# A change to a kernel

A Trainium2 kernel in raw Bass. Each change is traced through the code before it is run; then its result is given, and at the end why.

## The inputs

From the reference program:

~~~python
kernel_name = 'mk_hybrid_d1_jaxref_r4_fc7ed8'
~~~

The reference program's inputs, by name, type and shape:

~~~text
L0_attn_a_query: float32 [2, 1024, 512]
L0_attn_a_Wq: float32 [512, 512]
L0_attn_a_Wk: float32 [512, 512]
L0_attn_a_Wv: float32 [512, 512]
L0_attn_a_Wout: float32 [512, 512]
L0_attn_a_lambda_q1: float32 [16]
L0_attn_a_lambda_k1: float32 [16]
L0_attn_a_lambda_q2: float32 [16]
L0_attn_a_lambda_k2: float32 [16]
L0_attn_a_rms_weight: float32 [32]
L0_attn_b_ln_w: float32 [512]
L0_attn_b_ln_b: float32 [512]
L0_attn_b_W_in: float32 [512, 1536]
L0_attn_b_b_in: float32 [1536]
L0_attn_b_W_out: float32 [512, 512]
L0_attn_b_b_out: float32 [512]
L0_ffn_router_w: float32 [8, 512]
L0_ffn_down_w: float32 [8, 16, 512]
L0_ffn_up_w: float32 [8, 512, 16]
~~~

## The kernel

This version passes the check below. Parts that the changes do not touch are left out, as marked.

~~~python
from contextlib import ExitStack
import numpy as np
import concourse.bass as bass
from concourse import mybir
F32 = mybir.dt.float32
BF16 = mybir.dt.bfloat16
F32R = mybir.dt.float32r
ALU = mybir.AluOpType
ACT = mybir.ActivationFunctionType
AX = mybir.AxisListType
B, T, E = 2, 1024, 512
P = 128
NT = B * T // P
TB = T // P
KC = E // P
H = 16
D = E // H // 2
GH = 4
G = H // GH
NP = 2 * GH
HALF = T // 2
NX, IX = 8, 16
NROPE = E // 2
# ... lines 24 to 29 left out
class Step:
# ... lines 31 to 36 left out
    def times(self, per, add=0):
# ... lines 38 to 43 left out
    def slot(self):
        return self.c % self.stride
    def round(self, per, add=0):
# ... lines 47 to 67 left out
class Chain:
    def __init__(self, eng, sem, step, per, mark=None):
        self.eng, self.sem, self.step, self.per, self.n, self.mark = eng, sem, step, per, 0, mark
    def link(self, ins):
        self.n += 1
        ins.then_inc(self.sem, 1)
        value = self.step.times(self.per, self.n)
        if self.mark:
            wait_alone(self.eng, self.sem, value, self.mark)
        else:
            self.eng.wait_ge(self.sem, value)
# ... lines 79 to 83 left out
def shape_constants():
    f = np.float32
    bf = mybir.dt.np(BF16)
    inv = (f(1.0) / f(10000.0) ** (np.arange(0, D, 2, dtype=f) / f(D))).astype(f)
    ang = np.outer(np.arange(T, dtype=f), inv).astype(f)
    sign = np.where(np.arange(P) % 2 == 0, -1.0, 1.0).astype(f)
    rows = (np.arange(P) % D) // 2
    cos_a = np.cos(ang).astype(f).T[rows]
    sin_a = np.sin(ang).astype(f).T[rows] * sign[:, None]
    inv_b = (f(1.0) / f(10000.0) ** (np.arange(0, NROPE, 2, dtype=f) / f(NROPE))).astype(f)
    ang_b = np.repeat((np.arange(T, dtype=f)[:, None] * inv_b[None, :]).astype(f), 2, axis=-1)
    sgn = np.where(np.arange(NROPE) % 2 == 0, -1.0, 1.0).astype(f)
    rope_b = np.concatenate([np.cos(ang_b), np.sin(ang_b) * sgn], axis=1).astype(f)
    filt = np.exp(-0.5 * (np.linspace(0.0, 1.0, T // 2 + 1) / 0.15) ** 2)
    taps = np.fft.irfft(filt, n=T)
    u = np.arange(P + 2 * BAND)[None, :] - BAND - np.arange(P)[:, None]
    near = np.where(np.abs(u) <= BAND, taps[u % T], 0.0).astype(f)
    u = np.arange(3 * HALF)[None, :] - np.arange(P)[:, None]
    dist = np.minimum(u % T, (-u) % T)
    far = np.where(dist > BAND, taps[u % T], 0.0).astype(bf)
# ... lines 104 to 106 left out
    mask_t = np.ascontiguousarray(mask_s.T)
    heads = (i[:, None] // (2 * D) == i[None, :] // (2 * D)).astype(f) / (2 * D)
    tri = (np.arange(NX)[None, :] < np.arange(NX)[:, None]).astype(f).reshape(1, NX * NX)
    tri = np.broadcast_to(tri, (P, NX * NX)).copy()
    return {
        "c_cos": cos_a, "c_sin": sin_a, "c_rope": rope_b, "c_near": near, "c_far": far, "c_ident": ident,
# ... lines 113 to 118 stand in the diff
            return ctx.enter_context(nc.sbuf_tensor(name, shape, dt))
        def sem(name):
            return ctx.enter_context(nc.semaphore("a_" + name))
        self.cos, self.sin = sb("cos", [P, T]), sb("sin", [P, T])
        self.near = sb("near", [P, P + 2 * BAND])
        self.far = sb("far", [P, 3 * HALF], BF16)
        self.identb = sb("identb", [P, P], BF16)
# ... lines 126 to 133 stand in the diff
                         (self.headsum, "c_heads")):
            eng.dma_start(dst[:], a[src]).then_inc(self.s_const, 16)
        for n, name in enumerate(("lambda_q1", "lambda_k1", "lambda_q2", "lambda_k2")):
            eng.dma_start(self.lam_in[:, n], a[name].rearrange("(o d) -> o d", o=1).broadcast_to([P, D]))\
                .then_inc(self.s_const, 16)
def build(nc, a, out):
# ... lines 140 to 142 left out
    piece_scr = nc.dram_tensor("piece_scratch", (B * G, 2, 3, P, T), BF16, kind="Internal").ap()
    att_scr = nc.dram_tensor("att_scratch", (B * G, P, T), F32, kind="Internal").ap()
    qt_scr = nc.dram_tensor("qt_scratch", (NT, P, KC, P), F32, kind="Internal").ap()
    res_scr = nc.dram_tensor("res_scratch", (NT, P, E), F32, kind="Internal").ap()
    with ExitStack() as outer:
        s_ahead = outer.enter_context(nc.semaphore("ahead"))
        ident = outer.enter_context(nc.sbuf_tensor("ident", [P, P], F32))
        raws = outer.enter_context(nc.sbuf_tensor("raws", [P, 2 * G, T], F32))
# ... lines 151 to 156 left out
        with ExitStack() as ctx:
            early = Early(nc, ctx)
            normalise(nc, a, x_tiles, v_scr, piece_scr, ident, raws, early)
            attention(nc, a, v_scr, piece_scr, att_scr, ident, raws, win, wo, small, s_ahead, early)
        with ExitStack() as ctx:
            def sb(name, shape, dt=F32):
                return ctx.enter_context(nc.sbuf_tensor(name, shape, dt))
            w = dict(
                **small, ident=ident, tri=sb("tri", [P, NX, NX]), win=win, wo=wo,
                down=sb("down", [P, KC, NX * IX + NX]), up=sb("up", [P, E]), bout=sb("bout", [P, E]),
                wab=place[:, 0:B * KC * E].rearrange("p (b c e) -> p b c e", b=B, c=KC),
                wout=place[:, B * KC * E:(B + 1) * KC * E].rearrange("p (c e) -> p c e", c=KC),
                res=place[:, 3 * KC * E:3 * KC * E + R * E].rearrange("p (r e) -> p r e", r=R),
# ... lines 170 to 172 left out
def normalise(nc, a, x_tiles, v_scr, piece_scr, ident, raws, early):
    R, RX, RT, RB = 4, 8, 2, 4
# ... lines 175 to 178 left out
    with ExitStack() as ctx:
        def sb(name, shape, dt=F32):
            return ctx.enter_context(nc.sbuf_tensor("n_" + name, shape, dt))
        def sem(name):
            return ctx.enter_context(nc.semaphore("n_" + name))
# ... lines 184 to 197 left out
        tp = [ctx.enter_context(nc.psum_tensor(f"n_tp{i}", [P, E], F32)) for i in range(RT)]
        vp = [ctx.enter_context(nc.psum_tensor(f"n_vp{i}", [P, E], F32)) for i in range(RT)]
        pj = [ctx.enter_context(nc.psum_tensor(f"n_pj{i}", [P, HALF], F32)) for i in range(RB)]
# ... lines 201 to 203 left out
        s_stat, s_rstd, s_xn = sem("stat"), sem("rstd"), sem("xn")
# ... lines 205 to 209 left out
        def half(h):
            return slice(h * HALF, (h + 1) * HALF)
# ... lines 212 to 233 left out
        def _(sp):
            def load_x(t):
                if t >= R:
                    sp.wait_ge(s_xn, t - R + 1)
                sp.dma_start(x[:, t % R], x_tiles[t]).then_inc(s_x[t % R], 16)
            def load_w(n):
                sp.dma_start(stage[n], a[("Wv", "Wq", "Wk")[n]].rearrange("(c p) n -> p c n", p=P))\
                    .then_inc(s_win[n], 16)
            load_x(0)
            sp.dma_start(ident[:], a["c_ident"]).then_inc(s_ident, 16)
# ... lines 244 to 247 left out
            for s in range(1, NT + 6):
# ... lines 249 to 255 left out
                elif s == 3:
                    early.load_constants(sp, a)
                for p in turned_in(s - 1):
                    g, w, h, _ = projection(p)
                    sp.wait_ge(s_turn, turn_steps["least", p])
                    sp.dma_start(piece_scr[g, w, :, :, half(h)].rearrange("r p t -> p r t"), pieces[:, p % RB])\
# ... lines 262 to 267 stand in the diff
            def turn(p):
                raw, r = projection(p)[3], rot[:, p % RB]
                dve.wait_ge(s_raw, p + 1)
# ... lines 271 to 275 left out
                if p == 0:
                    dve.wait_ge(early.s_const, 16 * 12)
                    dve.wait_ge(s_wl, 3 * KC)
                h = projection(p)[2]
                vec.tensor_tensor(r, raw, early.cos[:, half(h)], ALU.mult).then_inc(s_turn, 1)
                dve.wait_ge(s_turn, turn_steps["swap", p])
                vec.tensor_tensor(swapped[:], swapped[:], early.sin[:, half(h)], ALU.mult).then_inc(s_turn, 1)
# ... lines 283 to 297 left out
            for s in range(NT + 6):
# ... lines 299 to 305 left out
                if 0 <= t < NT:
                    dve.wait_ge(s_rstd, 2 * t + 3)
# ... lines 308 to 316 left out
                if 0 <= t < NT:
                    dve.wait_ge(s_xth, t + 1)
                    if t >= RX:
                        dve.wait_ge(s_vp, t - RX + 1)
                        dve.wait_ge(s_pj, 2 * G * ((t - RX) // QUARTER + 1))
# ... lines 322 to 330 left out
                if s in WEIGHT_AT:
                    low_weight(WEIGHT_AT.index(s))
        @block.gpsimd
        def _(pool):
            nc.gpsimd.memset(mhalf[:], -0.5).then_inc(s_rstd, 1)
            pool.wait_ge(s_rstd, 1)
            for t in range(NT):
                pool.wait_ge(s_stat, 2 * t + 2)
                if t >= R:
                    pool.wait_ge(s_xn, t - R + 1)
# ... lines 341 to 346 stand in the diff
            def project(p):
                g, w, h, _ = projection(p)
                q = p // (2 * G)
# ... lines 350 to 354 left out
                rows = slice(g % G * P, (g % G + 1) * P)
                for c in range(KC):
                    for n, (w_, x_) in enumerate(((wh, xth), (wh, xtl), (wl, xth))):
                        mm = nc.tensor.matmul(pj[p % RB][:], w_[w + 1][:, c, rows], x_[:, c, cols],
                                              start=(c == 0 and n == 0), stop=(c == KC - 1 and n == 2))
                mm.then_inc(s_pj, 1)
            for s in range(NT + 6):
                t = s - 2
                if 0 <= t < NT:
# ... lines 364 to 366 left out
                    for c in range(KC):
                        mm = nc.tensor.transpose(tp[t % RT][:, c * P:(c + 1) * P], xn[:, t % R, c * P:(c + 1) * P],
                                                 ident[:])
                    mm.then_inc(s_tp, 1)
                t = s - 3
                if 0 <= t < NT:
# ... lines 373 to 376 left out
                    for c in range(KC):
                        if t == 0:
                            pe.wait_ge(s_wl, c + 1)
                        for n, (x_, w_) in enumerate(((xth, wh), (xtl, wh), (xth, wl))):
                            mm = nc.tensor.matmul(vp[t % RT][:], x_[:, c, x0:x0 + P], w_[0][:, c],
                                                  start=(c == 0 and n == 0), stop=(c == KC - 1 and n == 2))
                    mm.then_inc(s_vp, 1)
# ... lines 384 to 443 left out
RING = 3
SLOTS = 3
NPLAIN = 3
BANDS = ((0, 16, 32, 48, 64, 80), (64, 80, 96, 16, 32, 48))
PIECE = ((0, 1, 0, 2, 1, 0), (0, 0, 1, 0, 1, 2))
COARSE = (slice(0, 3 * D), slice(64, 64 + 3 * D))
SHIFT = (slice(6 * D, 6 * D + 2), slice(0, 2))
WIDE = SHIFT[0].stop
# ... lines 452 to 462 left out
RU, PU = row_steps(), prob_steps()
# ... lines 464 to 478 left out
PLAIN = [v for v in range(NV) if v not in BASES]
ADDED = {v: (b, SUMS[b][0]) for b in SUMS for v in SUMS[b][1]}
# ... lines 481 to 533 left out
    for first, _, name in sorted(wanted):
# ... lines 535 to 557 left out
def attention(nc, a, v_scr, piece_scr, att_scr, ident, raws, win, wo, small, s_ahead, early):
    NG = B * G
# ... lines 560 to 563 left out
    order = {name: k + 1 for k, name in enumerate(uses)}
# ... lines 565 to 569 left out
    place = {u[:3]: k for k, u in reversed(list(enumerate(UNITS)))}
# ... lines 571 to 575 left out
    with ExitStack() as ctx:
        def sb(name, shape, dt=F32):
            return ctx.enter_context(nc.sbuf_tensor(name, shape, dt))
        def sem(name):
            return ctx.enter_context(nc.semaphore(name))
        cos, sin, near, far, headsum, lam_in = (early.cos, early.sin, early.near, early.far, early.headsum,
                                                early.lam_in)
        identb, mask_s, mask_t = early.identb, early.mask_s, early.mask_t
        vg = sb("vg", [P, 2, TB, P])
        swapped, rot = sb("swapped", [P, T]), sb("rot", [P, T])
        pieces = sb("pieces", [P, 2, 3, T], BF16)
        ones = sb("ones", [P, 2 * D])
# ... lines 588 to 594 stand in the diff
        shp = sb("shp", [P, TB, 2, WIDE], BF16)
        rden = sb("rden", [P, 2, HALF])
        oT = sb("oT", [P, T])
        onat = sb("onat", [P, TB, P])
        onb = sb("onb", [P, TB, P], BF16)
        y = sb("y", [P, T])
        sq = sb("sq", [P, T])
        rs = onat[:].rearrange("p j c -> p (j c)")
        newton = onb[:].rearrange("p j c -> p (j c)").bitcast(F32)
        c15 = sb("c15", [P, 1])
        num = sb("num", [P, 2, HALF])
        score = [ctx.enter_context(nc.psum_tensor(f"score{i}", [P, 2, HALF], F32)) for i in range(RING)]
        acc = ctx.enter_context(nc.psum_tensor("acc", [P, HALF], F32))
        misc = ctx.enter_context(nc.psum_tensor("misc", [P, HALF], F32))
        miscb = misc[:].bitcast(BF16)
        s_lam = sem("a_lam")
        s_vg = [sem(f"a_vg{i}") for i in range(2)]
        s_unit, s_max, s_exp = sem("a_unit"), sem("a_max"), sem("a_exp")
# ... lines 613 to 630 stand in the diff
            if v in BASES:
                return base[:, BASES.index(v)]
            return plain[:, (n * len(PLAIN) + PLAIN.index(v)) % NPLAIN]
# ... lines 634 to 636 left out
        def added(engine, n, v):
            return n * len(ADDS[engine]) + ADDS[engine].index(v) + 1
        def rows_done(n, u):
# ... lines 640 to 654 stand in the diff
                if g >= 2:
                    sp.wait_ge(s_pv, 2 * NV * (g - 1))
                b8 = g // G * TB
                if g == 0:
                    for s_vout in early.s_vout:
                        sp.wait_ge(s_vout, 16 * NT // len(early.s_vout))
                sp.dma_start(vg[:, g % 2], v_scr[b8:b8 + TB, :, (g % G) * P:(g % G + 1) * P]
                             .rearrange("s p e -> p s e")).then_inc(s_vg[g % 2], 16)
# ... lines 663 to 674 stand in the diff
                sp.wait_ge(s_swap, 2 * G)
                sp.wait_ge(s_cosm, 2 * G)
                for c in range(KC):
                    sp.dma_start(win[c], a["W_in"].rearrange("(c p) n -> c p n", p=P)[c]).then_inc(s_ahead, 16)
                sp.dma_start(wo, a["Wout"].rearrange("(c p) n -> p c n", p=P)).then_inc(s_ahead, 16)
                for n in range(GH):
                    sp.dma_start(small["rms"][n * 2 * D:(n + 1) * 2 * D],
                                 a["rms_weight"].rearrange("(p o) -> p o", o=1)).then_inc(s_ahead, 16)
                for name, src in (("lnw", "ln_w"), ("lnb", "ln_b")):
                    sp.dma_start(small[name][:], a[src].rearrange("(c p) -> p c", p=P),
                                 allow_slow_non_contiguous=True).then_inc(s_ahead, 16)
            for n in range(SETS):
# ... lines 687 to 690 left out
                if n + 2 < SETS:
                    stack(n + 2)
# ... lines 693 to 697 left out
            sp.wait_ge(s_attdma, 16 * NG)
            sp.wait_ge(s_ahead, 16 * (KC + 1 + GH + 2))
        @block.tensor
        def _(pe):
# ... lines 702 to 704 left out
            def lowpass(name, g, h, parts):
                if 0 in parts:
                    take((name, g, h))
                if name == "turn":
                    pe.wait_ge(s_out, 4 * g + 4)
                    for i in range(4):
                        j = 4 * h + i
                        mm = nc.tensor.transpose(misc[:, i * P:(i + 1) * P], oT[:, j * P:(j + 1) * P], ident[:])
                elif name == "low":
# ... lines 714 to 721 left out
                    for n, (j, col, t0, cnt) in enumerate(win):
                        if 2 in parts:
                            mm = nc.tensor.matmul(misc[:, t0:t0 + cnt], onat[:, j], near[:, col:col + cnt],
                                                  start=False, stop=True, skip_group_check=True)
                else:
                    pe.wait_ge(s_sq, 4 * g + 2 * h + 2)
                    mm = nc.tensor.matmul(misc[:], headsum[:], sq[:, half(h)], start=True, stop=True)
                if PARTS.get(name, 1) - 1 in parts:
                    mm.then_inc(s_misc, 1)
            def denominators(n, h):
                take(("den", n, h))
                for v in TERMS[h]:
                    t0 = first_query(v)
# ... lines 735 to 737 left out
                    for head in range(GH):
                        mm = nc.tensor.matmul(misc[head * 2 * D:(head + 1) * 2 * D, t0:HALF], ones[:],
                                              tile_of(n, v)[:, head, t0:HALF], start=(v == TERMS[h][0]),
                                              stop=(v == TERMS[h][-1]), skip_group_check=True)
                mm.then_inc(s_misc, 1)
            def shifts(n, h):
                take(("shift", n, h))
                pe.wait_ge(s_sh, 2 * n + h + 1)
                for x in range(2):
                    for i in range(TB // 2):
                        c = x * HALF + i * P
                        mm = nc.tensor.transpose(miscb[0:WIDE, c:c + P], shp[:, h * TB // 2 + i, x], identb[:])
                mm.then_inc(s_misc, 1)
            def slot_free(k):
                if k >= RING:
                    kind, count = done[k - RING]
                    pe.wait_ge(s_max if kind == "rows" else s_exp, count)
            def rows(n, u):
                k = place["rows", n, u]
                i, heads = RU[u]
                width = (i + 1) * P
                if width <= HALF:
                    slot_free(k)
                    each = len(heads) // 2
                    banks = [score[k % RING][:, odd, 0:each * width].rearrange("p (a s) -> p a s", a=each)
                             for odd in range(2)]
# ... lines 764 to 771 stand in the diff
                        mm = nc.tensor.matmul(banks[odd][:, :, i * P:width], identb[:], mask, start=False, stop=True,
                                              skip_group_check=True)
                    mm.then_inc(s_unit, 1)
                    return
                for odd in range(2):
                    slot_free(k + odd)
                for c0, c1 in ((0, HALF), (HALF, width)):
# ... lines 779 to 786 stand in the diff
                                     start=False, stop=True, skip_group_check=True).then_inc(s_unit, 1)
            def probs(n, m):
                h, j, first = PU[m]
                k = place["probs", n, m]
                slot_free(k)
                t0 = max(j * P - h * HALF, 0)
# ... lines 793 to 800 stand in the diff
                        mm = nc.tensor.matmul(score[k % RING][:, x, t0:t0 + P], identb[:], mask_t[:], start=False,
                                              stop=True, skip_group_check=True)
                mm.then_inc(s_unit, 1)
            def values(n, v):
# ... lines 805 to 807 left out
                t0 = first_query(v)
                if j == 0 and q >= 1:
                    pe.wait_ge(s_acc, q)
                for head in range(GH):
                    x = slice(head * 2 * D, (head + 1) * 2 * D)
                    mm = nc.tensor.matmul(acc[x, t0:HALF], vg[:, n // 2 % 2, j, x], tile_of(n, v)[:, head, t0:HALF],
                                          start=(j == 0), stop=(j == (h + 1) * TB // 2 - 1), skip_group_check=True)
                mm.then_inc(s_pv, 1)
            for kind, x, u in EVENTS:
                if kind == "rows":
                    if u == 0:
                        pe.wait_ge(s_stack[x % SLOTS], 384 * (x // SLOTS + 1))
                    rows(x, u)
# ... lines 821 to 827 stand in the diff
                        pe.wait_ge(s_sheven, 2 * x + 2)
                        pe.wait_ge(s_shodd, 2 * x + 2)
                    probs(x, u)
# ... lines 831 to 842 left out
        def _(dve):
            def add(n, v):
                b, t0 = ADDED[v][0], first_query(v)
# ... lines 846 to 849 left out
                total = tile_of(n, b)[:, :, t0:HALF]
                nc.vector.tensor_tensor(total, total, tile_of(n, v)[:, :, t0:HALF], ALU.add).then_inc(s_add["dve"], 1)
            def swap(g, w):
                r = 2 * (g - G) + w
# ... lines 854 to 856 left out
                    .then_inc(s_swap, 1)
            def square(g, h):
                dve.wait_ge(s_misc, order["square", g, h])
# ... lines 860 to 866 stand in the diff
                dve.sem_inc(s_mread, 1)
            def maxima(n, u):
                i, heads = RU[u]
                width = (i + 1) * P
# ... lines 871 to 873 left out
                for odd in range(fills("rows", u)):
                    bank = score[(k + odd) % RING]
                    dve.wait_ge(s_unit, k + odd + 1)
                    if width > HALF:
                        dst = nm[:, i, heads[odd]:heads[odd] + 1]
                        src = bank[:].rearrange("p (o b) s -> p o (b s)", o=1)[:, :, 0:width]
                        out = dst.rearrange("p (a o) -> p a o", o=1)
                    elif len(heads) == 2:
                        src = bank[:, :, 0:width]
                        out = nm[:, i, heads[0]:heads[1] + 1].rearrange("p (a o) -> p a o", o=1)
                    else:
                        src = bank[:, :, 0:2 * width].rearrange("p b (x s) -> p b x s", x=2)
                        out = nm[:, i].rearrange("p (x b o) -> p b x o", b=2, o=1)
                    nc.vector.tensor_reduce(out, src, AX.X, ALU.max, negate=True).then_inc(s_max, 1)
# ... lines 888 to 916 left out
            for h in range(2):
# ... lines 918 to 921 left out
                r = rs[:, half(h)]
                ch.link(nc.vector.tensor_tensor(newton[:], r, r, ALU.mult))
                ch.link(nc.vector.tensor_tensor(newton[:], newton[:], sq[:, half(h)], ALU.mult))
                ch.link(nc.vector.scalar_tensor_tensor(newton[:], newton[:], 1.5, r, ALU.add, ALU.mult))
                nc.vector.tensor_tensor(y[:, half(h)], y[:, half(h)], newton[:], ALU.mult).then_inc(s_att, 1)
                dve.wait_ge(s_att, 2 * g + h + 1)
# ... lines 928 to 934 stand in the diff
                    act.wait_ge(s_att, 2 * g)
                src = misc[:].rearrange("p (j c) -> p j c", j=4)
                nc.scalar.copy(onat[:, 4 * h:4 * h + 4], src).then_inc(s_nat, 1)
                nc.scalar.copy(onb[:, 4 * h:4 * h + 4], src).then_inc(s_nat, 1)
                act.wait_ge(s_nat, 4 * g + 2 * h + 2)
# ... lines 940 to 946 stand in the diff
                if g >= 1:
                    act.wait_ge(s_attdma, 16 * g)
                    act.wait_ge(s_att, 2 * g - 1 + h)
                nc.scalar.copy(y[:, half(h)], misc[:]).then_inc(s_sq, 1)
                nc.scalar.activation(sq[:, half(h)], misc[:], ACT.Square).then_inc(s_sq, 1)
                act.wait_ge(s_sq, 4 * g + 2 * h + 2)
                act.sem_inc(s_mread, 1)
            def root(g, h):
# ... lines 955 to 957 left out
                r = rs[:, half(h)]
                nc.scalar.activation(r, sq[:, half(h)], ACT.Ln, scale=-2.0).then_inc(s_rs, 1)
                act.wait_ge(s_rs, 4 * g + 2 * h + 1)
                nc.scalar.activation(r, r, ACT.Exp, scale=-0.5).then_inc(s_rs, 1)
            def numerator(n, h):
                q = 2 * n + h
                act.wait_ge(s_pv, n * NV + (NV if h else NV // 3))
                if q >= 2:
                    act.wait_ge(s_out, q - 1)
# ... lines 967 to 970 left out
                else:
                    nc.scalar.copy(num[:, h], acc[:]).then_inc(s_acc, 1)
            def norm(n, h):
                q = 2 * n + h
                act.wait_ge(s_misc, order["den", n, h])
                if q >= 2:
                    act.wait_ge(s_out, q - 1)
# ... lines 978 to 980 left out
            def cast(g, w, part):
                act.wait_ge(s_rot, 12 * (g - G) + 6 * w + 2 + 2 * part)
                if part == 0 and g > G:
                    act.wait_ge(s_piece[w], 16 * (g - G))
                nc.scalar.copy(pieces[:, w, part], rot[:]).then_inc(s_rot, 1)
            def prob_of(n, m):
                h, _, first = PU[m]
                v, k, t0 = m // 2, place["probs", n, m], first_query(m // 2)
# ... lines 989 to 992 left out
                else:
                    before = n * len(PLAIN) + PLAIN.index(v) - NPLAIN
# ... lines 995 to 1032 left out
        def _(pool):
            def rotate(g, w, part):
                ch = Chain(pool, s_rot, Step(None, g - G, 2), 12)
                ch.n = 6 * w + (0, 3, 5)[part]
                if part == 0:
                    pool.wait_ge(s_swap, 2 * (g - G) + w + 1)
                    nc.gpsimd.tensor_tensor(rot[:], raws[:, 2 * (g - G) + w], cos[:], ALU.mult).then_inc(s_cosm, 1)
                    ch.link(nc.gpsimd.tensor_tensor(swapped[:], swapped[:], sin[:], ALU.mult))
                    pool.wait_ge(s_cosm, 2 * (g - G) + w + 1)
                    ch.link(nc.gpsimd.tensor_tensor(rot[:], rot[:], swapped[:], ALU.add))
                elif part == 1:
                    pool.wait_ge(s_rot, 12 * (g - G) + ch.n)
                    ch.link(nc.gpsimd.tensor_tensor(rot[:], rot[:], pieces[:, w, 0], ALU.subtract))
                else:
                    pool.wait_ge(s_rot, 12 * (g - G) + ch.n)
                    ch.link(nc.gpsimd.tensor_tensor(pieces[:, w, 2], rot[:], pieces[:, w, 1], ALU.subtract))
                    pieces_out(g, w)
            def add(n, v):
                b, t0 = ADDED[v][0], first_query(v)
# ... lines 1052 to 1058 left out
            def pieces_out(g, w):
                pool.dma_start(piece_scr[g, w].rearrange("p r t -> r p t"), pieces[:, w]).then_inc(s_piece[w], 16)
            def shift_pieces(n, h):
# ... lines 1062 to 1066 left out
                hi, lo = (shp[:, c, :, SHIFT[0].start + s::-SHIFT[0].start] for s in range(2))
# ... lines 1068 to 1070 left out
            def output(n, h):
# ... lines 1072 to 1074 left out
                if n % 2 == 0:
                    if g > 0:
                        pool.wait_ge(s_misc, order["turn", g - 1, h])
                    nc.gpsimd.tensor_tensor(oT[:, half(h)], num[:, h], rden[:, h], ALU.mult).then_inc(s_out, 1)
                else:
                    nc.gpsimd.tensor_tensor(num[:, h], num[:, h], rden[:, h], ALU.mult).then_inc(s_mul, 1)
                    pool.wait_ge(s_mul, n + h)
                    pool.wait_ge(s_out, q - 1)
                    nc.gpsimd.tensor_tensor(oT[:, half(h)], oT[:, half(h)], num[:, h], ALU.add).then_inc(s_out, 1)
            def normalised(g, h):
# ... lines 1085 to 1087 left out
                r = rs[:, half(h)]
                ch.link(nc.gpsimd.tensor_tensor(newton[:], r, r, ALU.mult))
                ch.link(nc.gpsimd.tensor_tensor(newton[:], newton[:], sq[:, half(h)], ALU.mult))
                ch.link(nc.gpsimd.tensor_tensor(newton[:], newton[:], c15[:].broadcast_to([P, HALF]), ALU.add))
# ... lines 1092 to 1102 stand in the diff
                        add(x, u)
                elif kind == "rotate":
                    rotate(*x)
# ... lines 1106 to 1111 left out
R = 4
NH = NX * IX
NHL = NH + NX
class Experts:
    def __init__(self, nc, ctx, pre, w):
        def sb(name, shape, dt=F32):
            return ctx.enter_context(nc.sbuf_tensor(pre + name, shape, dt))
        def sem(name):
            return ctx.enter_context(nc.semaphore(pre + name))
# ... lines 1121 to 1129 left out
        self.half = sb("half", [P, 2])
        self.s_x, self.s_stat, self.s_rstd = sem("s_x"), sem("s_stat"), sem("s_rstd")
# ... lines 1132 to 1197 left out
    def act_exps(self, act, t, hl):
# ... lines 1199 to 1203 left out
        self.nc.scalar.activation(self.we[:, k], hl[:, NH:NHL], ACT.Exp, bias=self.top[:, k],
                                  accum_out=self.tot[:, k]).then_inc(self.s_e, 1)
# ... lines 1206 to 1210 left out
    def pe_turn(self, pe, t, bank):
# ... lines 1212 to 1214 left out
        for c in range(KC):
            mm = self.nc.tensor.transpose(bank[:, c * P:(c + 1) * P], self.n1[:, t % 2, c * P:(c + 1) * P],
                                          self.w["ident"][:])
        mm.then_inc(self.s_t1, 1)
    def pe_down(self, pe, t, hl):
# ... lines 1220 to 1222 left out
        for c in range(KC):
            mm = self.nc.tensor.matmul(hl[:, 0:NHL], self.n1T[:, t % 2, c * P:(c + 1) * P], self.w["down"][:, c],
# ... lines 1225 to 1235 left out
def middle(nc, a, x_tiles, att_scr, qt_scr, res_scr, w):
    with ExitStack() as ctx:
        def sb(name, shape, dt=F32):
            return ctx.enter_context(nc.sbuf_tensor("m_" + name, shape, dt))
        def sem(name):
            return ctx.enter_context(nc.semaphore("m_" + name))
        def bank(name):
            return ctx.enter_context(nc.psum_tensor("m_" + name, [P, E], F32))
        ident, wab, bout = w["ident"], w["wab"], w["bout"]
        ex = Experts(nc, ctx, "m_", w)
# ... lines 1246 to 1248 left out
        win, wo, wout, res = w["win"], w["wo"], w["wout"], w["res"]
# ... lines 1250 to 1260 left out
        sw, sq = sb("sw", [P, NROPE]), sb("sq", [P, E])
        ss, rinv = sb("ss", [P, 2, 1]), sb("rinv", [P, 2, 1])
        qT = sb("qT", [P, 2, KC, P])
        summed = sb("summed", [P, B, E])
        ones = sb("ones", [P, 1])
        acol = sb("acol", [P, B, KC])
        t0, t1, hl, bw, bu, b0, b1, tq = (bank(n) for n in ("t0", "t1", "hl", "bw", "bu", "b0", "b1", "tq"))
        s_const, s_constb, s_bias, s_fold = (sem(n) for n in ("const", "constb", "bias", "fold"))
# ... lines 1269 to 1272 left out
        s_t2, s_hT, s_q, s_k, s_v, s_kb, s_vb, s_qb = (sem(n) for n in ("t2", "hT", "q", "k", "v", "kb", "vb", "qb"))
        s_ss, s_rinv, s_kv, s_summed, s_tq, s_qT = (sem(n) for n in ("ss", "rinv", "kv", "summed", "tq", "qT"))
        s_rk, s_rq, s_grown = sem("rk"), sem("rq"), sem("grown")
        s_res, s_fold2, s_col, s_acol, s_wab = (sem(n) for n in ("res", "fold2", "col", "acol", "wab"))
        s_resd = [sem(f"resd{i}") for i in range(R)]
# ... lines 1278 to 1312 left out
        def _(pe):
# ... lines 1314 to 1339 left out
            for s in range(NT + 4):
                t = s - 3
                if 0 <= t < NT:
# ... lines 1343 to 1347 left out
                    for c in range(KC):
                        mm = nc.tensor.transpose(t1[:, c * P:(c + 1) * P], h2[:, t % 2, c * P:(c + 1) * P], ident[:])
# ... lines 1350 to 1377 left out
                if 0 <= t < NT:
# ... lines 1379 to 1381 left out
                    for c in range(KC):
                        mm = nc.tensor.transpose(tq[:, c * P:(c + 1) * P], q[:, t % 2, c * P:(c + 1) * P], ident[:])
# ... lines 1384 to 1392 left out
        def _(dve):
# ... lines 1394 to 1439 left out
            for s in range(NT + 5):
# ... lines 1441 to 1493 left out
                if 0 <= t < NT:
# ... lines 1495 to 1498 left out
                    vec.scalar_tensor_tensor(v[:, i], k[:, i], rinv[:, i], v[:, i], ALU.mult, ALU.mult)\
                        .then_inc(s_kv, 1)
# ... lines 1501 to 1516 left out
        def _(act):
            nc.scalar.preload_act_table_set("exp_and_others")
            for c in range(KC):
                act.wait_ge(s_fold, c + 1)
                nc.scalar.copy(woh[:, c], wo[:, c]).then_inc(s_wh, 1)
            def round_a(t):
# ... lines 1523 to 1525 left out
                nc.scalar.copy(aTh[:, t % 2], aT[:, t % 2]).then_inc(s_aTh, 1)
            round_a(0)
            for c in range(KC):
                act.wait_ge(s_fold2, c + 2)
                nc.scalar.copy(winh[:, c], win[c]).then_inc(s_wh, 1)
            for s in range(NT + 4):
                t = s - 3
                if 0 <= t < NT:
# ... lines 1534 to 1536 left out
                    nc.scalar.copy(hTh[:, t % 2], t1[:]).then_inc(s_hT, 1)
                if 0 <= s - 1 < NT:
                    ex.act_n1T(act, s - 1, t0)
                if 0 <= s - 2 < NT:
                    ex.act_gaT(act, s - 2, bu)
                if s + 1 < NT:
# ... lines 1543 to 1548 stand in the diff
                    act.wait_ge(ex.s_x2, t + 1)
                    if t >= R:
# ... lines 1551 to 1562 stand in the diff
                    if t >= 2:
                        act.wait_ge(s_qTd[t % 2], t // 2 * 16)
                    nc.scalar.copy(qT[:, t % 2].rearrange("p c t -> p (c t)"), tq[:]).then_inc(s_qT, 1)
# ... lines 1566 to 1570 left out
        def _(pool):
            g = nc.gpsimd
            ex.pool_start(pool)
            g.memset(ones[:], 1.0).then_inc(ex.s_half, 1)
            def rotate(t, x, chain):
                ch = Chain(pool, chain, Step(None, t, 1), 3)
                left = x[:, t % 2, 0:NROPE]
                pairs = left.rearrange("p (n two) -> p n two", two=2)[:, :, ::-1]
                swp = sw[:].rearrange("p (n two) -> p n two", two=2)
                ch.link(g.tensor_tensor(swp, pairs, rope[:, t % TB, 1].rearrange("p (n two) -> p n two", two=2),
                                        ALU.mult))
                ch.link(g.tensor_tensor(left, left, rope[:, t % TB, 0], ALU.mult))
                ch.link(g.tensor_tensor(left, left, sw[:], ALU.add))
            pool.wait_ge(s_constb, 16 * NCONSTB)
            pool.wait_ge(s_wl, KC)
            for s in range(NT + 5):
                t = s - 4
# ... lines 1588 to 1599 stand in the diff
                    if t % TB == 0:
                        g.tensor_copy(summed[:, t // TB], v[:, t % 2]).then_inc(s_summed, 1)
                    else:
# ... lines 1603 to 1621 stand in the diff
    with ExitStack() as ctx:
        def sb(name, shape, dt=F32):
            return ctx.enter_context(nc.sbuf_tensor("l_" + name, shape, dt))
        def sem(name):
            return ctx.enter_context(nc.semaphore("l_" + name))
        def bank(name):
            return ctx.enter_context(nc.psum_tensor("l_" + name, [P, E], F32))
        ex = Experts(nc, ctx, "l_", w)
        qT, res = sb("qT", [P, R, KC, P]), sb("res", [P, R, E])
        z = [bank("z0"), bank("z1")]
        t0, hl, bu = bank("t0"), bank("hl"), bank("bu")
        s_in = [sem(f"in{i}") for i in range(R)]
        s_z = sem("z")
        s_out = [sem(f"out{i}") for i in range(R)]
        block = ctx.enter_context(nc.Block())
        @block.sync
        def _(sp):
            for t in range(NT):
                if t >= R:
                    sp.wait_ge(ex.s_x, t - R + 1)
                sp.dma_start(qT[:, t % R], qt_scr[t]).then_inc(s_in[t % R], 16)
                sp.dma_start(res[:, t % R], res_scr[t]).then_inc(s_in[t % R], 16)
# ... lines 1644 to 1729 left out
~~~

## The check

Each version is built for the chip and then run in the instruction-level simulator with its race detector on. The run must end, and the outputs must be finite and agree with the reference within bounds. A version can fail by a data race, a semaphore race, a deadlock, NaN or inf, wrong values, a read of memory that it has not written, or a refusal by the build. The simulator fills memory that was never written with NaN and refuses most reads of bytes that still belong to an earlier tile.

## Change 1, to the kernel above

~~~diff
--- before.py
+++ after.py
@@ -113,6 +113,8 @@
         "c_identb": ident.astype(bf), "c_mask_s": mask_s, "c_mask_t": mask_t, "c_heads": heads,
         "c_tri": tri,
     }
+def parity(x, odd):
+    return x.rearrange("q (b p) t -> q p b t", p=2)[:, odd]
 class Early:
     def __init__(self, nc, ctx):
         def sb(name, shape, dt=F32):
@@ -126,8 +128,21 @@
         self.mask_s, self.mask_t = sb("mask_s", [P, P], BF16), sb("mask_t", [P, P], BF16)
         self.headsum = sb("headsum", [P, P])
         self.lam_in = sb("lam_in", [P, 4, D])
-        self.s_const = sem("const")
+        self.q0, self.k0 = sb("q0", [P, GH, T], BF16), sb("k0", [P, GH, T], BF16)
+        self.s_const, self.s_ones = sem("const"), sem("ones")
+        self.s_stack = [sem(f"stack{i}") for i in range(SLOTS)]
         self.s_vout = [sem(f"vout{i}") for i in range(4)]
+    def stack(self, eng, piece_scr, q, k, n):
+        for w, dst in enumerate((q, k)):
+            for odd in range(2):
+                for r, piece in zip(BANDS[odd], PIECE[w]):
+                    src = piece_scr[n // 2, w, piece].rearrange("(b p w d) t -> w p d b t", p=2, w=2, d=D)
+                    eng.dma_start(parity(dst[r:r + D], odd), src[n % 2, odd]).then_inc(self.s_stack[n % SLOTS], 16)
+    def constant_rows(self, pool, gpsimd, q, k, before):
+        for n, (dst, value) in enumerate(((parity(k[SHIFT[0]], 0), 1.0), (parity(q[0:D], 1), 0.0),
+                                          (parity(k[0:D], 1), 0.0), (parity(k[SHIFT[1]], 1), 1.0))):
+            gpsimd.memset(dst, value).then_inc(self.s_ones, 1)
+            pool.wait_ge(self.s_ones, before + n + 1)
     def load_constants(self, eng, a):
         for dst, src in ((self.cos, "c_cos"), (self.sin, "c_sin"), (self.near, "c_near"), (self.far, "c_far"),
                          (self.identb, "c_identb"), (self.mask_s, "c_mask_s"), (self.mask_t, "c_mask_t"),
@@ -262,6 +277,7 @@
                         .then_inc(s_first[p % RB], 16)
             for i in range(RB):
                 sp.wait_ge(s_first[i], 16 * (NTURN // RB))
+            early.stack(sp, piece_scr, early.q0, early.k0, 0)
         @block.vector
         def _(dve):
             vec = nc.vector
@@ -341,6 +357,8 @@
                 nc.gpsimd.tensor_scalar(rstd[:, t % R], mv[:, t % R, 1:2], EPS, None, ALU.add).then_inc(s_rstd, 1)
                 pool.wait_ge(s_rstd, 2 * t + 2)
                 nc.gpsimd.tensor_tensor(rstd[:, t % R], rstd[:, t % R], mhalf[:], ALU.pow).then_inc(s_rstd, 1)
+            pool.wait_ge(s_rstd, 2 * NT + 1)
+            early.constant_rows(pool, nc.gpsimd, early.q0, early.k0, 0)
         @block.tensor
         def _(pe):
             pe.wait_ge(s_ident, 16)
@@ -588,7 +606,8 @@
         lam_p = sb("lam_p", [P, 2, D])
         lam_e = sb("lam_e", [P, 2, 1])
         nlam = sb("nlam", [P, 1])
-        qst, kst = sb("qst", [P, SLOTS, GH, T], BF16), sb("kst", [P, SLOTS, GH, T], BF16)
+        qst, kst = ([first] + [sb(f"{name}{i}", [P, GH, T], BF16) for i in range(1, SLOTS)]
+                    for name, first in (("q", early.q0), ("k", early.k0)))
         plain = sb("plain", [P, NPLAIN, GH, HALF])
         base = sb("base", [P, len(BASES), GH, HALF])
         nm = sb("nm", [P, TB, GH])
@@ -613,18 +632,16 @@
         s_misc, s_mread = sem("a_misc"), sem("a_mread")
         s_swap, s_cosm, s_rot, s_chain = sem("a_swap"), sem("a_cosm"), sem("a_rot"), sem("a_chain")
         s_piece = [sem(f"a_piece{i}") for i in range(2)]
-        s_stack = [sem(f"a_stack{i}") for i in range(SLOTS)]
+        s_stack = early.s_stack
         s_sh, s_coarse, s_sheven, s_shodd = sem("a_sh"), sem("a_coarse"), sem("a_sheven"), sem("a_shodd")
         s_pv, s_rden, s_acc = sem("a_pv"), sem("a_rden"), sem("a_acc")
         s_add = {"dve": sem("a_addv"), "pool": sem("a_addp")}
         s_mul = sem("a_mul")
-        s_out, s_ones = sem("a_out"), sem("a_ones")
+        s_out, s_ones = sem("a_out"), early.s_ones
         s_nat, s_sq, s_rs, s_att = sem("a_nat"), sem("a_sq"), sem("a_rs"), sem("a_att")
         s_newton = sem("a_newton")
         s_attdma = sem("a_attdma")
         block = ctx.enter_context(nc.Block())
-        def parity(x, odd):
-            return x.rearrange("q s (b p) t -> q p s b t", p=2)[:, odd]
         def half(h):
             return slice(h * HALF, (h + 1) * HALF)
         def tile_of(n, v):
@@ -640,15 +657,6 @@
             return n * ROW_SLOTS[NRU] + ROW_SLOTS[u + 1]
         def probs_done(n, v):
             return n * NPU + 2 * v + 2
-        def stack_half(eng, n, w):
-            g, slot = n // 2, n % SLOTS
-            if g >= G:
-                eng.wait_ge(s_piece[w], 16 * (g - G + 1))
-            for odd in range(2):
-                for r, piece in zip(BANDS[odd], PIECE[w]):
-                    src = piece_scr[g, w, piece].rearrange("(b p w d) t -> w p d b t", p=2, w=2, d=D)
-                    eng.dma_start(parity((qst, kst)[w][r:r + D], odd)[:, slot], src[n % 2, odd])\
-                        .then_inc(s_stack[slot], 16)
         @block.sync
         def _(sp):
             def load_v(g):
@@ -663,12 +671,14 @@
             def stack(n):
                 if n >= SLOTS:
                     sp.wait_ge(s_pv, NV * (n - SLOTS + 1))
-                for w in range(2):
-                    stack_half(sp, n, w)
+                g, slot = n // 2, n % SLOTS
+                if g >= G:
+                    for s_out_of in s_piece:
+                        sp.wait_ge(s_out_of, 16 * (g - G + 1))
+                early.stack(sp, piece_scr, qst[slot], kst[slot], n)
             def store(g):
                 sp.wait_ge(s_att, 2 * g + 2)
                 sp.dma_start(att_scr[g], y[:]).then_inc(s_attdma, 16)
-            stack_half(sp, 0, 0)
             load_v(0)
             stack(1)
             def weights_ahead():
@@ -764,8 +774,8 @@
                     for x in range(each):
                         for odd in range(2):
                             c, head = COARSE[odd], heads[2 * x + odd]
-                            nc.tensor.matmul(banks[odd][:, x], qst[c, n % SLOTS, head, i * P:width],
-                                             kst[c, n % SLOTS, head, 0:width], start=(x == 0), stop=False,
+                            nc.tensor.matmul(banks[odd][:, x], qst[n % SLOTS][c, head, i * P:width],
+                                             kst[n % SLOTS][c, head, 0:width], start=(x == 0), stop=False,
                                              skip_group_check=True)
                     mask = mask_s[:].rearrange("p (o s) -> p o s", o=1).broadcast_to([P, each, P])
                     for odd in range(2):
@@ -779,8 +789,8 @@
                     for odd in range(2):
                         c = COARSE[odd]
                         nc.tensor.matmul(score[(k + odd) % RING][:, c0 // HALF, 0:c1 - c0],
-                                         qst[c, n % SLOTS, heads[odd], i * P:width],
-                                         kst[c, n % SLOTS, heads[odd], c0:c1], start=True, stop=(c0 == 0),
+                                         qst[n % SLOTS][c, heads[odd], i * P:width],
+                                         kst[n % SLOTS][c, heads[odd], c0:c1], start=True, stop=(c0 == 0),
                                          skip_group_check=True)
                 for odd in range(2):
                     nc.tensor.matmul(score[(k + odd) % RING][:, 1, i * P - HALF:width - HALF], identb[:], mask_s[:],
@@ -793,8 +803,8 @@
                 diag = j >= 4 * h
                 for x in range(2):
                     c = FULL[x]
-                    mm = nc.tensor.matmul(score[k % RING][:, x, t0:HALF], kst[c, n % SLOTS, first + x, j * P:(j + 1) * P],
-                                          qst[c, n % SLOTS, first + x, h * HALF + t0:(h + 1) * HALF], start=True,
+                    mm = nc.tensor.matmul(score[k % RING][:, x, t0:HALF], kst[n % SLOTS][c, first + x, j * P:(j + 1) * P],
+                                          qst[n % SLOTS][c, first + x, h * HALF + t0:(h + 1) * HALF], start=True,
                                           stop=not diag, skip_group_check=True)
                 if diag:
                     for x in range(2):
@@ -821,7 +831,7 @@
                 elif kind == "probs":
                     if u == 0:
                         pe.wait_ge(s_vg[x // 2 % 2], 16 * (x // 4 + 1))
-                        pe.wait_ge(s_ones, 7)
+                        pe.wait_ge(s_ones, 3 + 4 * SLOTS)
                         pe.wait_ge(s_sheven, 2 * x + 1)
                         pe.wait_ge(s_shodd, 2 * x + 1)
                     elif u == NPU // 3:
@@ -860,7 +870,7 @@
                 nc.vector.tensor_scalar(sq[:, half(h)], misc[:], EPS, -0.5, ALU.add, ALU.mult).then_inc(s_mread, 1)
             def shift_even(n, h):
                 dve.wait_ge(s_misc, order["shift", n, h])
-                nc.vector.tensor_copy(parity(qst[SHIFT[0]], 0)[:, n % SLOTS, :, half(h)],
+                nc.vector.tensor_copy(parity(qst[n % SLOTS][SHIFT[0]], 0)[:, :, half(h)],
                                       miscb[SHIFT[0], :].rearrange("p (x t) -> p x t", x=2)).then_inc(s_sheven, 1)
                 dve.wait_ge(s_sheven, 2 * n + h + 1)
                 dve.wait_ge(s_shodd, 2 * n + h + 1)
@@ -928,7 +938,6 @@
         @block.scalar
         def _(act):
             nc.scalar.preload_act_table_set("natural_log_exp_and_others")
-            stack_half(act, 0, 1)
             def turned(g, h):
                 act.wait_ge(s_misc, order["turn", g, h])
                 if g >= 1:
@@ -940,7 +949,7 @@
                 act.sem_inc(s_mread, 1)
             def shift_odd(n, h):
                 act.wait_ge(s_misc, order["shift", n, h])
-                nc.scalar.copy(parity(qst[SHIFT[1]], 1)[:, n % SLOTS, :, half(h)],
+                nc.scalar.copy(parity(qst[n % SLOTS][SHIFT[1]], 1)[:, :, half(h)],
                                miscb[SHIFT[1], :].rearrange("p (x t) -> p x t", x=2)).then_inc(s_shodd, 1)
             def filtered(g, h):
                 act.wait_ge(s_misc, order["low", g, h])
@@ -1092,11 +1101,11 @@
                 ch.link(nc.gpsimd.tensor_tensor(newton[:], newton[:], r, ALU.mult))
                 nc.gpsimd.tensor_tensor(y[:, half(h)], y[:, half(h)], newton[:], ALU.mult).then_inc(s_att, 1)
                 pool.wait_ge(s_att, 2 * g + h + 1)
-            for n, (dst, value) in enumerate(((shp[:], 0.0), (c15[:], 1.5), (ones[:], 1.0), (parity(kst[SHIFT[0]], 0), 1.0),
-                                              (parity(qst[0:D], 1), 0.0), (parity(kst[0:D], 1), 0.0),
-                                              (parity(kst[SHIFT[1]], 1), 1.0))):
+            for n, (dst, value) in enumerate(((shp[:], 0.0), (c15[:], 1.5), (ones[:], 1.0))):
                 nc.gpsimd.memset(dst, value).then_inc(s_ones, 1)
-                pool.wait_ge(s_ones, n + 1)
+                pool.wait_ge(s_ones, 5 + n)
+            for i in range(1, SLOTS):
+                early.constant_rows(pool, nc.gpsimd, qst[i], kst[i], 3 + 4 * i)
             for kind, x, u in EVENTS:
                 if kind == "add":
                     if u in ADDS["pool"]:
@@ -1543,6 +1552,12 @@
                     round_a(s + 1)
                 if 0 <= s - 1 < NT:
                     ex.act_exps(act, s - 1, hl)
+                t = s - 3
+                if 0 <= t < NT:
+                    act.wait_ge(s_kb, t + 1)
+                    if t >= 2:
+                        act.wait_ge(s_rinv, t - 1)
+                    nc.scalar.activation(sq[:], k[:, t % 2], ACT.Square, accum_out=ss[:, t % 2]).then_inc(s_ss, 1)
                 t = s - 2
                 if 0 <= t < NT:
                     act.wait_ge(s_grow, 2 * t + 2)
@@ -1551,12 +1566,6 @@
                         act.wait_ge(s_resd[t % R], t // R * 16)
                     nc.scalar.activation(res[:, t % R], ex.x2[:, t % R], ACT.Identity, bias=shift[:, t % R],
                                          scale=grow[:, t % R]).then_inc(s_grown, 1)
-                t = s - 3
-                if 0 <= t < NT:
-                    act.wait_ge(s_kb, t + 1)
-                    if t >= 2:
-                        act.wait_ge(s_rinv, t - 1)
-                    nc.scalar.activation(sq[:], k[:, t % 2], ACT.Square, accum_out=ss[:, t % 2]).then_inc(s_ss, 1)
                 t = s - 4
                 if 0 <= t < NT:
                     act.wait_ge(s_tq, t + 1)
@@ -1588,12 +1597,25 @@
                 if 0 <= t < NT:
                     pool.wait_ge(s_qb, t + 1)
                     rotate(t, q, s_rq)
+                t = s - 3
+                if 0 <= t < NT:
+                    pool.wait_ge(s_grown, t + 1)
+                    g.tensor_tensor(res[:, t % R], res[:, t % R], bout[:], ALU.add).then_inc(s_res, 1)
+                    pool.wait_ge(s_res, t + 1)
+                    pool.dma_start(res_scr[t], res[:, t % R]).then_inc(s_resd[t % R], 16)
                 if s < NT:
                     ex.pool_rstd(pool, s)
                 t = s - 2
                 if 0 <= t < NT:
                     pool.wait_ge(s_rr, 2 * t + 2)
                     g.tensor_tensor(rr[:, t % R], rr[:, t % R], ex.half[:], ALU.pow).then_inc(s_r, 1)
+                t = s - 3
+                if 0 <= t < NT:
+                    pool.wait_ge(s_ss, t + 1)
+                    if t >= 2:
+                        pool.wait_ge(s_kv, t - 1)
+                    g.tensor_tensor(rinv[:, t % 2], ss[:, t % 2], ex.half[:, 0:1], ALU.pow).then_inc(s_rinv, 1)
+                    rotate(t, k, s_rk)
                 t = s - 4
                 if 0 <= t < NT:
                     pool.wait_ge(s_kv, t + 1)
@@ -1603,19 +1625,6 @@
                         pool.wait_ge(s_summed, t)
                         g.tensor_tensor(summed[:, t // TB], summed[:, t // TB], v[:, t % 2], ALU.add)\
                             .then_inc(s_summed, 1)
-                t = s - 2
-                if 0 <= t < NT:
-                    pool.wait_ge(s_grown, t + 1)
-                    g.tensor_tensor(res[:, t % R], res[:, t % R], bout[:], ALU.add).then_inc(s_res, 1)
-                    pool.wait_ge(s_res, t + 1)
-                    pool.dma_start(res_scr[t], res[:, t % R]).then_inc(s_resd[t % R], 16)
-                t = s - 3
-                if 0 <= t < NT:
-                    pool.wait_ge(s_ss, t + 1)
-                    if t >= 2:
-                        pool.wait_ge(s_kv, t - 1)
-                    g.tensor_tensor(rinv[:, t % 2], ss[:, t % 2], ex.half[:, 0:1], ALU.pow).then_inc(s_rinv, 1)
-                    rotate(t, k, s_rk)
             for i in range(R):
                 pool.wait_ge(s_resd[i], 16 * (NT // R))
 def last(nc, a, out_tiles, qt_scr, res_scr, w):
~~~

### Trace

1. The diff, in order.
   - `parity` becomes a module function on 3-D tensors.
   - `Early` gains `q0`, `k0` ([P, 4, 1024] BF16), `s_ones`, `s_stack`, and the methods `stack` and `constant_rows`.
   - The sync block of `normalise` ends with `early.stack(..., 0)`.
   - Its gpsimd block ends with `constant_rows(..., 0)`.
   - `qst`, `kst` become lists of SLOTS tensors, slot 0 being the early pair.
   - `s_stack`, `s_ones` alias the early semaphores.
   - `stack_half` and both its calls for n = 0 go; `stack(n)` waits on both `s_piece`.
   - Matmul operands and the two shift copies are reindexed.
   - The probs wait becomes `3 + 4 * SLOTS`; the memsets are renumbered.
   - `middle`, scalar: Square(s-3) moves ahead of the `s_grown` activation.
   - `middle`, gpsimd: the `res` add moves to t = s-3 and earlier in the round; `rinv` and rotate k move before `summed`.

2. Shapes. `parity` turns [rows, 4, T] into [rows, 2, T]. The source `"(b p w d) t -> w p d b t"` with p=2, w=2, d=16 gives b=2, and `src[n % 2, odd]` is [16, 2, 1024], matching `dst[r:r + D]`. In `shift_even` the target is `[:, :, half(h)]`, [2, 2, 512]; `miscb` has 1024 BF16 columns, split to [2, 2, 512]. The matmul slices lose only the slot index. The generator yields exactly two lists of three tensors, since SLOTS is 3. All fit.

3. Are the `s_stack` counts kept? `stack` issues 2 x 2 x 6 = 24 DMAs, 24 * 16 = 384. PE waits `384 * (x // SLOTS + 1)`. Set 0 brings slot 0 to 384 and set 3 to 768. Set 3 is issued only after `s_pv >= NV * 1`, which follows PE's wait for 384 on set 0. So every wait is met by one set of increments. Slot 1 is first filled by `stack(1)`, slot 2 by `stack(2)` inside the loop. The counts agree.

4. Does the early stack read finished data? It reads `piece_scr[0]`, written by the sync DMAs on `s_first[p % RB]`. Just before it, `sp.wait_ge(s_first[i], 16 * (NTURN // RB))` runs for every i. The Trainium skill's page on DMA says that queue order does not order two DMAs but the full completion semaphore does; that wait is present. Later gpsimd writes to `piece_scr` go to g >= G, other bytes. The block may end with these DMAs in flight, but `q0`, `k0` belong to the context that also covers `attention`, and PE waits 384 there. The read is ordered.

5. Do `constant_rows` and the early DMAs touch the same bytes? They run on different engines with no wait between them. Even heads: DMA rows are 0 to 95 by `BANDS[0]`, the memset of k is rows 96:98. Odd heads: `BANDS[1]` covers 16 to 111, the memsets cover rows 0:16 and then 0:2 of k. No row of one head parity is in both. The two memsets of k rows 0:16 and 0:2 do overlap, and `pool.wait_ge(self.s_ones, before + n + 1)` stands between them. Rows 96:98 of even q and 0:2 of odd q are filled by the shift copies, as before. The disjoint rows close the question.

6. `s_ones` by hand. In `normalise`: 1, 2, 3, 4, each waited. In `attention`: `5 + n` gives 5, 6, 7. Then i=1 has before = 7 and waits 8 to 11; i=2 has before = 11 and waits 12 to 15. PE waits 3 + 12 = 15. One engine makes all increments and waits after each. The preliminary wait in `normalise` is `2 * NT + 1` on `s_rstd`: one memset plus two per tile, exactly reached. The shift copies of any slot follow `shift_pieces` on gpsimd, issued after all memsets and their waits. Rows matmuls read only `COARSE`, 0:48 even and 64:112 odd, all filled by DMA. Other uses of `s_ones` in left-out lines cannot be judged.

7. Can the double wait in `stack(n)` lock? Formerly the same sync queue waited `s_piece[0]`, issued 12 DMAs, then waited `s_piece[1]`. Now both waits come first. `s_piece[1]` comes from rotate and cast of group g, which on the printed lines need no DMA of set n with w=0. The value `16 * (g - G + 1)` is unchanged. No cycle forms.

8. Space. The `normalise` phase grows by 2 * 4 * 1024 * 2 = 16 KiB per partition. The `attention` phase keeps 48 KiB for q and k. The allocations of `normalise` are mostly in left-out lines, so its total cannot be formed. Known members such as `raws` (32 KiB) and cos with sin (8 KiB) leave room under 208 KiB, but this remains a risk.

9. Scalar reorder in `middle`. At s=5 Square handles t=2 and waits `s_kb >= 3`, `s_rinv >= 1`; then the activation handles t=3. `s_rinv >= 1` is tile 0, produced in gpsimd round 3. The activation's output is needed by gpsimd's add of tile 3, now in round 6. `s_resd[t % R]` at t=4, ACT round 6, needs tile 0, stored in gpsimd round 3. No wait points forward. `sq` and `ss` stay written by the same queue, with the `s_rinv` guard moved along with the Square.

10. Gpsimd reorder. At s=5: rotate q(1); add res(2), which waits `s_grown >= 3`, ACT round 4; rstd(5); r(3); rinv(2) waits `s_ss >= 3` and `s_kv >= 1`; rotate k(2); summed(1) waits `s_kv >= 2`. Could rinv(2) need summed(1)? Square(2) needs kb(2); a two-slot `v` makes vb(2) need only summed(0), done in round 4. kv(1) needs rinv(1), done in round 4. The last trip, s = NT+4, does summed(NT-1); res(NT-1) runs at s = NT+2. `s_res` and `s_summed` values still rise in tile order. All tiles are covered.

11. Did anyone lean on the old gpsimd order? Formerly rotate k(t) came after summed(t-1), so `s_rk` implied that read of `v`. Now it implies summed(t-2). The write of `v` on vector is in left-out lines. Its printed reader, `scalar_tensor_tensor(v[:, i], ...)`, writes the slot of its own tile before `s_kv`, which summed waits for. Whether a bias write one round ahead of kv has its own `s_summed` wait cannot be seen; the deciding line is left out. Nothing printed shows a race.

12. Weighing. The riskiest new access is the early fill of `q0`, `k0` beside gpsimd memsets, closed by disjoint rows, the `s_first` waits and the 384 wait on PE. Remaining doubts are the unseen SBUF total of `normalise` and vector's unseen guard on `v`. No printed line leads to a fault, so the forecast is a pass.

Verdict before the run: it passes the check (chance of passing: 77 in 100).

### Result

The version passed the check.

## Why change 1 passed

A near version failed with a data race:

~~~text
RaceCondition: Single-core race (core 0)
WRITE(k0) without proper synchronization with prior op WRITE(k0) which is Pool instruction #8, but this WRITE is only synchronized with Pool instructions through #5.
Prior Instruction I-549 :  PL Memset out=[dt.bfloat16@k0_set+1024:[[4096, 16], [2048, 2], [1, 1024]]] mode=Const constant=0  update:S[a_ones]++1
Current Instruction I-550 :  PL Memset out=[dt.bfloat16@k0_set+1024:[[4096, 2], [2048, 2], [1, 1024]]] mode=Const constant=16256  update:S[a_ones]++1
~~~

From that version to this one (the hunks that bear on the fault; 5 others are left out):

~~~diff
--- before.py
+++ after.py
@@ -139,8 +139,9 @@
                     src = piece_scr[n // 2, w, piece].rearrange("(b p w d) t -> w p d b t", p=2, w=2, d=D)
                     eng.dma_start(parity(dst[r:r + D], odd), src[n % 2, odd]).then_inc(self.s_stack[n % SLOTS], 16)
-    def constant_rows(self, pool, gpsimd, q, k):
-        for dst, value in ((parity(k[SHIFT[0]], 0), 1.0), (parity(q[0:D], 1), 0.0), (parity(k[0:D], 1), 0.0),
-                           (parity(k[SHIFT[1]], 1), 1.0)):
+    def constant_rows(self, pool, gpsimd, q, k, before):
+        for n, (dst, value) in enumerate(((parity(k[SHIFT[0]], 0), 1.0), (parity(q[0:D], 1), 0.0),
+                                          (parity(k[0:D], 1), 0.0), (parity(k[SHIFT[1]], 1), 1.0))):
             gpsimd.memset(dst, value).then_inc(self.s_ones, 1)
+            pool.wait_ge(self.s_ones, before + n + 1)
     def load_constants(self, eng, a):
         for dst, src in ((self.cos, "c_cos"), (self.sin, "c_sin"), (self.near, "c_near"), (self.far, "c_far"),
@@ -350,5 +351,4 @@
             nc.gpsimd.memset(mhalf[:], -0.5).then_inc(s_rstd, 1)
             pool.wait_ge(s_rstd, 1)
-            early.constant_rows(pool, nc.gpsimd, early.q0, early.k0)
             for t in range(NT):
                 pool.wait_ge(s_stat, 2 * t + 2)
@@ -358,4 +358,6 @@
                 pool.wait_ge(s_rstd, 2 * t + 2)
                 nc.gpsimd.tensor_tensor(rstd[:, t % R], rstd[:, t % R], mhalf[:], ALU.pow).then_inc(s_rstd, 1)
+            pool.wait_ge(s_rstd, 2 * NT + 1)
+            early.constant_rows(pool, nc.gpsimd, early.q0, early.k0, 0)
         @block.tensor
         def _(pe):
@@ -1100,9 +1102,9 @@
                 nc.gpsimd.tensor_tensor(y[:, half(h)], y[:, half(h)], newton[:], ALU.mult).then_inc(s_att, 1)
                 pool.wait_ge(s_att, 2 * g + h + 1)
-            for dst, value in ((shp[:], 0.0), (c15[:], 1.5), (ones[:], 1.0)):
+            for n, (dst, value) in enumerate(((shp[:], 0.0), (c15[:], 1.5), (ones[:], 1.0))):
                 nc.gpsimd.memset(dst, value).then_inc(s_ones, 1)
+                pool.wait_ge(s_ones, 5 + n)
             for i in range(1, SLOTS):
-                early.constant_rows(pool, nc.gpsimd, qst[i], kst[i])
-            pool.wait_ge(s_ones, 3 + 4 * SLOTS)
+                early.constant_rows(pool, nc.gpsimd, qst[i], kst[i], 3 + 4 * i)
             for kind, x, u in EVENTS:
                 if kind == "add":
~~~

The place most easily broken is the pair of Pool memsets in `constant_rows` that overlap. `parity(k[0:D], 1)` writes 0.0 to rows 0 to 15 of the odd heads, and `parity(k[SHIFT[1]], 1)` then writes 1.0 to rows 0 and 1 of the same heads. The ones must land last. What keeps this right is `pool.wait_ge(self.s_ones, before + n + 1)` after each memset, with `before` 0, 7 and 11. Pool alone increments the semaphore in the printed lines, so each value means that the memset just issued is complete.

The near version lacked that wait. Its message names exactly this pair: 16 partitions with constant 0, then 2 with 16256, which is bf16 1.0. "Only synchronized with Pool instructions through #5" likely points to the `mhalf` memset, the last one it waited for; #6 to #8 are then the first three constant memsets. Its single wait for `3 + 4 * SLOTS` came after all of them.

The rule comes from the message: a later Pool write over an earlier one needs proper synchronization even on one engine, such as a wait or an explicit drain between them. The skill page on GPSIMD warns where a different core wrote the bytes. Both operands start at partition 0, so core 0 serves both, and harm on a chip is not shown (not run).

The trace in hindsight. The forecast was right. Step 5 decided it: it found the two memsets of k that overlap and quoted the wait between them; step 6 recounted the values 1 to 4, 5 to 7, 8 to 11 and 12 to 15. Step 12 ranked the DMA fill beside the memsets as riskiest, though step 5 had shown those rows disjoint.

Step 10 is false in "The last trip, s = NT+4, does summed(NT-1)". With t = s - 4 that is s = NT+3; at NT+4 the guard fails. Coverage is unaffected.

Step 6 on `shift_pieces`, step 8 on space and step 11 on the write of `v` rested on left-out lines. The pass settles the space doubt and, for the simulator, the guard on `v` and the order of the shift copies.

To carry over. When constant fills move into a helper called from several blocks, check each pair of Pool memsets whose rows overlap for a completion wait between them, and recount its value from the starting count passed at each call.
